# Two-layer graph network with mixture-of-experts feed-forward blocks over 6250 nodes

A Trainium2 kernel in Tile, and a series of changes to it. Each change is traced through the code, then its result is given.

The kernel runs three edge aggregations and two expert feed-forward blocks over 6250 nodes of 256 features and 100000 edges, with node rows kept in `X` and feature-major activations in `A` and `B`. Each `edge_pass` walks 782 columns of up to 128 edges: GpSimd gathers rows of a DRAM table, TensorE sums rows of equal target through a weighted equality matrix, and an accumulating indirect DMA adds the sums into one of four DRAM buffers picked by `c % NACC`. `first_of_equals` sends repeated targets of a column to spare rows from N upward, so the indices of one DMA are unique. `sums_dense` loads the four buffers in steps of at most 256 rows, adds them, transposes the result and multiplies it by a weight. Recorded accesses to tiles and DRAM tensors order the engines and DMAs; pools opened in `with` blocks reuse SBUF and PSUM after they close.

## The inputs

The reference program's inputs, by name, type and shape:

~~~text
x: float32 [6250, 256]
src: int32 [100000]
dst: int32 [100000]
edge_weight: float32 [100000]
L0_gnn_eps: float32 [1]
L0_gnn_W1: float32 [256, 256]
L0_gnn_b1: float32 [256]
L0_gnn_g1: float32 [256]
L0_gnn_be1: float32 [256]
L0_gnn_W2: float32 [256, 256]
L0_gnn_b2: float32 [256]
L0_gnn_g2: float32 [256]
L0_gnn_be2: float32 [256]
L0_ffn_Wr: float32 [256, 8]
L0_ffn_br: float32 [8]
L0_ffn_ln_g: float32 [8, 256]
L0_ffn_ln_b: float32 [8, 256]
L0_ffn_W1: float32 [8, 256, 1024]
L0_ffn_b1: float32 [8, 1024]
L0_ffn_W2: float32 [8, 1024, 256]
L0_ffn_b2: float32 [8, 256]
L1_gnn_c1_w1: float32 [256, 256]
L1_gnn_c1_b1: float32 [256]
L1_gnn_c1_w2: float32 [256, 256]
L1_gnn_c1_b2: float32 [256]
L1_gnn_c1_g: float32 [256]
L1_gnn_c1_b: float32 [256]
L1_gnn_bn1_g: float32 [256]
L1_gnn_bn1_b: float32 [256]
L1_gnn_c2_w1: float32 [256, 256]
L1_gnn_c2_b1: float32 [256]
L1_gnn_c2_w2: float32 [256, 256]
L1_gnn_c2_b2: float32 [256]
L1_gnn_c2_g: float32 [256]
L1_gnn_c2_b: float32 [256]
L1_gnn_bn2_g: float32 [256]
L1_gnn_bn2_b: float32 [256]
L1_ffn_sW1: float32 [256, 256]
L1_ffn_sb1: float32 [256]
L1_ffn_sW2: float32 [256, 128]
L1_ffn_sb2: float32 [128]
L1_ffn_sW3: float32 [128, 256]
L1_ffn_sb3: float32 [256]
L1_ffn_eW1: float32 [4, 256, 128]
L1_ffn_eb1: float32 [4, 128]
L1_ffn_eW2: float32 [4, 128, 64]
L1_ffn_eb2: float32 [4, 64]
L1_ffn_eW3: float32 [4, 64, 256]
L1_ffn_eb3: float32 [4, 256]
L1_ffn_gW: float32 [256, 4]
L1_ffn_gb: float32 [4]
~~~

## The kernel

This version passes the check below.

~~~python
from contextlib import ExitStack
import concourse.bass as bass
import concourse.tile as tile
from concourse import mybir
from concourse._compat import with_exitstack
F32 = mybir.dt.float32
I32 = mybir.dt.int32
AF = mybir.ActivationFunctionType
OP = mybir.AluOpType
AX = mybir.AxisListType
PSUM = bass.MemoryType.PSUM
P = 128
N = 6250
D = 256
KD = D // P
E = 100000
NT = (N + P - 1) // P
TG = 7
NG = NT // TG
BT = 4
TB = BT * P
SB = 2
NACC = 4
NROW = 6400
EC = E // P
ER = E - EC * P
NC = EC + (1 if ER else 0)
EG = 46
X0 = 8
H0 = 1024
X1 = 4
BNC = 250
EPS = 1e-5
VECS = [
    ("L0_gnn_b1", 2), ("L0_gnn_g1", 2), ("L0_gnn_be1", 2),
    ("L0_gnn_b2", 2), ("L0_gnn_g2", 2), ("L0_gnn_be2", 2),
    ("L1_gnn_c1_b2", 2), ("L1_gnn_c1_g", 2), ("L1_gnn_c1_b", 2),
    ("L1_gnn_bn1_g", 2), ("L1_gnn_bn1_b", 2),
    ("L1_gnn_c2_b2", 2), ("L1_gnn_c2_g", 2), ("L1_gnn_c2_b", 2),
    ("L1_gnn_bn2_g", 2), ("L1_gnn_bn2_b", 2),
    ("L0_ffn_ln_g", 2 * X0), ("L0_ffn_ln_b", 2 * X0), ("L0_ffn_b1", 8 * X0),
    ("L1_ffn_sb1", 2), ("L1_ffn_sb2", 1), ("L1_ffn_eb1", X1),
]
VAT, NV = {}, 0
for _n, _k in VECS:
    VAT[_n] = NV
    NV += _k
def rows_of(t):
    return min(P, N - t * P)
@with_exitstack
def gnn_ffn_kernel(ctx: ExitStack, tc: tile.TileContext, a: dict, out: bass.AP):
    nc = tc.nc
    def dram(name, rows):
        return nc.dram_tensor(name, (rows, D), F32, kind="Internal").ap()
    tables = [dram(f"table{i}", N) for i in range(3)]
    accs = [[dram(f"acc{i}_{k}", NROW) for k in range(NACC)] for i in range(3)]
    const = ctx.enter_context(tc.tile_pool(name="const", bufs=1))
    big = ctx.enter_context(tc.tile_pool(name="big", bufs=1))
    small = ctx.enter_context(tc.tile_pool(name="small", bufs=3))
    X = big.tile([P, NT, D], F32, name="X")
    A = big.tile([P, KD, N], F32, name="A")
    def load_edges(ap, name, dt):
        t = const.tile([P, NC], dt, name=name)
        if ER:
            nc.gpsimd.memset(t[:, EC:], 0)
        nc.sync.dma_start(t[:, :EC], ap[:EC * P].rearrange("(p c) -> p c", p=P))
        if ER:
            nc.sync.dma_start(t[:ER, EC:], ap[EC * P:].rearrange("(p c) -> p c", c=1))
        return t
    def load_groups(g):
        t0, t1 = g * TG, (g + 1) * TG
        full = [t for t in range(t0, t1) if rows_of(t) == P]
        nc.sync.dma_start(X[:, t0:t0 + len(full), :],
                          a["x"][t0 * P:(t0 + len(full)) * P].rearrange("(t p) d -> p t d", p=P))
        for t in range(t0 + len(full), t1):
            nc.sync.dma_start(X[:rows_of(t), t, :], a["x"][t * P:t * P + rows_of(t)])
    def store_group(table, src, g):
        t0, t1 = g * TG, (g + 1) * TG
        full = [t for t in range(t0, t1) if rows_of(t) == P]
        nc.sync.dma_start(table[t0 * P:(t0 + len(full)) * P].rearrange("(t p) d -> p t d", p=P),
                          src[:, :len(full), :])
        for t in range(t0 + len(full), t1):
            nc.sync.dma_start(table[t * P:t * P + rows_of(t)], src[:rows_of(t), t - t0, :])
    load_groups(0)
    s_i = load_edges(a["src"], "s_i", I32)
    d_i = load_edges(a["dst"], "d_i", I32)
    for g in range(1, NG):
        load_groups(g)
    w_e = load_edges(a["edge_weight"], "w_e", F32)
    vec = const.tile([P, NV], F32, name="vec")
    nc.sync.dma_start(vec, a["vecs"])
    def v(name, k=0):
        return vec[:, VAT[name] + k:VAT[name] + k + 1]
    jp = const.tile([P, P], I32, name="jp")
    nc.gpsimd.iota(jp, pattern=[[1, P]], base=0, channel_multiplier=-1)
    ident = const.tile([P, P], F32, name="ident")
    nc.vector.tensor_scalar(ident, jp, 0.0, None, op0=OP.is_equal)
    before = const.tile([P, P], F32, name="before")
    nc.vector.tensor_scalar(before, jp, 0.0, None, op0=OP.is_lt)
    spare_i = const.tile([P, 1], I32, name="spare_i")
    nc.gpsimd.iota(spare_i, pattern=[[1, 1]], base=N, channel_multiplier=1)
    spare = const.tile([P, 1], F32, name="spare")
    nc.vector.tensor_copy(spare, spare_i)
    ones = const.tile([1, P], F32, name="ones")
    nc.gpsimd.memset(ones, 1.0)
    eps_c = const.tile([P, 1], F32, name="eps_c")
    nc.gpsimd.memset(eps_c, EPS)
    zero = const.tile([P, D], F32, name="zero")
    nc.gpsimd.memset(zero, 0.0)
    geps = const.tile([P, 1], F32, name="geps")
    e_ap = a["L0_gnn_eps"]
    nc.sync.dma_start(geps, bass.AP(tensor=e_ap.tensor, offset=e_ap.offset, ap=[[0, P], [1, 1]]))
    nc.vector.tensor_scalar(geps, geps, 1.0, None, op0=OP.add)
    t_f = const.tile([P, NC], F32, name="t_f")
    idx = const.tile([P, NC], I32, name="idx")
    def clear(i, src, first=0, t0=0, t1=NROW // P):
        for k in range(first, NACC):
            nc.sync.dma_start(accs[i][k].rearrange("(p t) d -> p t d", p=P)[:, t0:t1, :],
                              src[:, None, :].to_broadcast([P, t1 - t0, D]))
    def weight(pool, name, shape, src, **kw):
        t = pool.tile(shape, F32, name=name, **kw)
        nc.sync.dma_start(t, src)
        return t
    def square(pool, name):
        return weight(pool, name, [P, KD, D], a[name].rearrange("(k p) m -> p k m", p=P))
    def row(pool, name):
        n = a[name].shape[0]
        return weight(pool, name, [1, n], a[name].rearrange("(o n) -> o n", o=1))
    def ln_stats(tiles):
        n = len(tiles)
        mv = small.tile([P, TG, 2], F32, name="ln_mv")
        if any(t.shape[0] < P for t in tiles):
            nc.vector.memset(mv, 1.0)
        for i, t in enumerate(tiles):
            r = t.shape[0]
            st = small.tile([P, 6], F32, name="ln_st")
            nc.vector.bn_stats(st[:r], t)
            nc.vector.bn_aggr(mv[:r, i, :], st[:r])
        rstd = small.tile([P, TG], F32, name="ln_rstd")
        nc.scalar.activation(rstd[:, :n], mv[:, :n, 1], AF.Sqrt, bias=eps_c)
        nc.vector.reciprocal(rstd[:, :n], rstd[:, :n])
        return mv, rstd
    def ln_apply(dst, src, mv, rstd, i):
        r = src.shape[0]
        nc.vector.tensor_scalar(dst, src, mv[:r, i, 0:1], rstd[:r, i:i + 1],
                                op0=OP.subtract, op1=OP.mult)
    def x_tiles(g):
        return [X[:rows_of(t), t, :] for t in range(g * TG, (g + 1) * TG)]
    def to_features(psum, dst, src):
        r = src.shape[0]
        tp = psum.tile([P, KD, P], F32, name="tp")
        for k in range(KD):
            nc.tensor.transpose(tp[:, k, :r], src[:, k * P:(k + 1) * P], ident[:r, :r])
        nc.scalar.copy(dst, tp[:, :, :r])
    def bn_coeffs(Z, gamma, beta, k):
        st = small.tile([P, N // BNC, 6], F32, name="bn_st", bufs=2)
        for i in range(N // BNC):
            nc.vector.bn_stats(st[:, i, :], Z[:, k, i * BNC:(i + 1) * BNC])
        mv = small.tile([P, 2], F32, name="bn_mv")
        nc.vector.bn_aggr(mv, st.rearrange("p c s -> p (c s)"))
        sc = small.tile([P, 1], F32, name="bn_sc")
        nc.scalar.activation(sc, mv[:, 1:2], AF.Sqrt, bias=eps_c)
        nc.vector.reciprocal(sc, sc)
        nc.vector.tensor_tensor(sc, sc, gamma, OP.mult)
        sh = small.tile([P, 1], F32, name="bn_sh")
        nc.vector.tensor_tensor(sh, mv[:, 0:1], sc, OP.mult)
        nc.vector.tensor_tensor(sh, beta, sh, OP.subtract)
        return sc, sh
    def pieces(step):
        return [(n0, min(step, N - n0)) for n0 in range(0, N, step)]
    def bn_relu(Z, g, b, residual=None):
        for k in range(KD):
            sc, sh = bn_coeffs(Z, v(g, k), v(b, k), k)
            for n0, n in pieces(3 * TB):
                z = Z[:, k, n0:n0 + n]
                if residual is None:
                    nc.scalar.activation(z, z, AF.Relu, bias=sh, scale=sc)
                else:
                    nc.vector.scalar_tensor_tensor(z, z, sc, residual[:, k, n0:n0 + n],
                                                   op0=OP.mult, op1=OP.add)
                    nc.scalar.activation(z, z, AF.Relu, bias=sh)
    def add_bias(dst, ps, bias, turn):
        if turn % 2:
            nc.vector.tensor_scalar(dst, ps, bias, None, op0=OP.add)
        else:
            nc.scalar.activation(dst, ps, AF.Identity, bias=bias)
    def dense(psum, W, rhs, dst, bias, n):
        for m in range(KD):
            ps = psum.tile([P, TB], F32, name="dense")
            for k in range(KD):
                nc.tensor.matmul(ps[:, :n], W[:, k, m * P:(m + 1) * P], rhs(k),
                                 start=(k == 0), stop=(k == KD - 1))
            add_bias(dst(m), ps[:, :n], v(bias, m), m)
    def first_of_equals(c0, c1, psum, work):
        n = c1 - c0
        ct = work.tile([P, EG], F32, name="ct")
        for q0 in range(c0, c1, 4):
            qs = range(q0, min(q0 + 4, c1))
            pt = psum.tile([P, 4, P], F32, name="pt")
            for c in qs:
                nc.tensor.transpose(pt[:, c - q0, :], t_f[:, c:c + 1].to_broadcast([P, P]), ident)
            for c in qs:
                scr = work.tile([P, P], F32, name="scr")
                nc.vector.scalar_tensor_tensor(scr, pt[:, c - q0, :], t_f[:, c:c + 1], before,
                                               op0=OP.is_equal, op1=OP.mult,
                                               accum_out=ct[:, c - c0:c - c0 + 1])
        off = work.tile([P, EG], F32, name="off")
        tf = t_f[:, c0:c1]
        nc.vector.tensor_scalar(off[:, :n], tf, float(N), None, op0=OP.is_ge)
        nc.vector.tensor_tensor(ct[:, :n], ct[:, :n], off[:, :n], OP.add)
        nc.vector.tensor_scalar(ct[:, :n], ct[:, :n], 0.0, None, op0=OP.is_gt)
        nc.vector.tensor_scalar(off[:, :n], tf, spare, -1.0, op0=OP.subtract, op1=OP.mult)
        nc.vector.tensor_tensor(off[:, :n], off[:, :n], ct[:, :n], OP.mult)
        nc.vector.tensor_tensor(idx[:, c0:c1], off[:, :n], tf, OP.add)
    def edge_pass(i, source, target=None):
        prepare = target is not None
        if prepare:
            nc.vector.tensor_copy(t_f, target)
        with tc.tile_pool(name=f"eg{i}", bufs=10) as gp, tc.tile_pool(name=f"ew{i}", bufs=4) as wp, \
                tc.tile_pool(name=f"ept{i}", bufs=3, space=PSUM) as ptp, \
                tc.tile_pool(name=f"epm{i}", bufs=4, space=PSUM) as pmp:
            if prepare:
                first_of_equals(0, min(EG, NC), ptp, wp)
            for e0 in range(0, NC, EG):
                e1 = min(NC, e0 + EG)
                if i + 1 < len(accs):
                    z = wp.tile([P, D], F32, name="z")
                    nc.vector.memset(z, 0.0)
                    step = -(-(NROW // P) * EG // NC)
                    z0 = e0 // EG * step
                    if z0 < NROW // P:
                        clear(i + 1, z, t0=z0, t1=min(z0 + step, NROW // P))
                if prepare and e1 < NC:
                    first_of_equals(e1, min(e1 + EG, NC), ptp, wp)
                for q0 in range(e0, e1, 4):
                    pt = ptp.tile([P, 4, P], F32, name="pt")
                    for c in range(q0, min(q0 + 4, e1)):
                        r = P if c < EC else ER
                        g = gp.tile([P, D], F32, name="g")
                        nc.gpsimd.indirect_dma_start(
                            out=g[:r], out_offset=None, in_=tables[i],
                            in_offset=bass.IndirectOffsetOnAxis(ap=source[:r, c:c + 1], axis=0))
                        nc.tensor.transpose(pt[:r, c - q0, :r], t_f[:r, c:c + 1].to_broadcast([r, r]),
                                            ident[:r, :r])
                        sw = wp.tile([P, P], F32, name="sw")
                        nc.vector.tensor_scalar(sw[:r, :r], pt[:r, c - q0, :r], t_f[:r, c:c + 1],
                                                w_e[:r, c:c + 1], op0=OP.is_equal, op1=OP.mult)
                        pm = pmp.tile([P, D], F32, name="pm")
                        nc.tensor.matmul(pm[:r], sw[:r, :r], g[:r], start=True, stop=True)
                        m = gp.tile([P, D], F32, name="m")
                        nc.scalar.copy(m[:r], pm[:r])
                        nc.gpsimd.indirect_dma_start(
                            out=accs[i][c % NACC],
                            out_offset=bass.IndirectOffsetOnAxis(ap=idx[:r, c:c + 1], axis=0),
                            in_=m[:r], in_offset=None, compute_op=OP.add)
    def sums_dense(i, W, Z, bias):
        with tc.tile_pool(name=f"sd{i}", bufs=2) as sp, \
                tc.tile_pool(name=f"sdt{i}", bufs=3, space=PSUM) as tpp, \
                tc.tile_pool(name=f"sdp{i}", bufs=4, space=PSUM) as pp:
            for n0, n in pieces(TB):
                hT = sp.tile([P, KD, TB], F32, name="hT")
                for c0 in range(0, n, SB * P):
                    q = min(SB, (n - c0 + P - 1) // P)
                    cn = min(n - c0, q * P)
                    r0 = n0 + c0
                    parts = []
                    for k in range(NACC):
                        s = sp.tile([P, SB, D], F32, name=f"s{k}")
                        nc.sync.dma_start(
                            s[:, :q, :],
                            accs[i][k][r0:r0 + q * P].rearrange("(t p) d -> p t d", p=P))
                        parts.append(s)
                    for x, y in ((0, 1), (2, 3), (0, 2)):
                        nc.vector.tensor_tensor(parts[x][:, :q, :], parts[x][:, :q, :],
                                                parts[y][:, :q, :], OP.add)
                    tp = tpp.tile([P, KD, SB * P], F32, name="tp")
                    for k in range(KD):
                        for t in range(q):
                            nc.tensor.transpose(tp[:, k, t * P:(t + 1) * P],
                                                parts[0][:, t, k * P:(k + 1) * P], ident)
                    nc.scalar.copy(hT[:, :, c0:c0 + cn], tp[:, :, :cn])
                dense(pp, W, lambda k: hT[:, k, :n], lambda m: Z[:, m, n0:n0 + n], bias, n)
    def add_back(Z, name):
        with tc.tile_pool(name=name, bufs=3, space=PSUM) as pp:
            for t in range(NT):
                r = rows_of(t)
                ps = pp.tile([P, D], F32, name="back")
                for k in range(KD):
                    nc.tensor.transpose(ps[:r, k * P:(k + 1) * P], Z[:, k, t * P:t * P + r], ident)
                nc.vector.tensor_tensor(X[:r, t, :], X[:r, t, :], ps[:r], OP.add)
    def softmax(T, n):
        mx = small.tile([P, NT], F32, name="sm_mx", bufs=1)
        nc.vector.tensor_reduce(mx, T, AX.X, OP.max)
        nc.vector.tensor_tensor(T, T, mx[:, :, None].to_broadcast([P, NT, n]), OP.subtract)
        nc.scalar.activation(T, T, AF.Exp)
        nc.vector.tensor_reduce(mx, T, AX.X, OP.add)
        nc.vector.reciprocal(mx, mx)
        nc.vector.tensor_tensor(T, T, mx[:, :, None].to_broadcast([P, NT, n]), OP.mult)
    def top2(pool, T, n):
        rank = pool.tile([P, NT, n], F32, name="rank")
        nc.vector.memset(rank, 0.0)
        gt = pool.tile([P, NT, n], F32, name="gt")
        for j in range(n):
            one = T[:, :, j:j + 1]
            nc.vector.tensor_tensor(gt[:, :, :j + 1], one.to_broadcast([P, NT, j + 1]),
                                    T[:, :, :j + 1], OP.is_gt)
            if j + 1 < n:
                nc.vector.tensor_tensor(gt[:, :, j + 1:], one.to_broadcast([P, NT, n - j - 1]),
                                        T[:, :, j + 1:], OP.is_ge)
            nc.vector.tensor_tensor(rank, rank, gt, OP.add)
        nc.vector.tensor_scalar(rank, rank, 2.0, None, op0=OP.is_lt)
        return rank
    def normalize(T, sel, n):
        nc.vector.tensor_tensor(T, T, sel, OP.mult)
        sm = small.tile([P, NT], F32, name="nm_sm", bufs=1)
        nc.vector.tensor_reduce(sm, T, AX.X, OP.add)
        nc.vector.reciprocal(sm, sm)
        nc.vector.tensor_tensor(T, T, sm[:, :, None].to_broadcast([P, NT, n]), OP.mult)
    with tc.tile_pool(name="ln0", bufs=2) as lp:
        for g in range(NG):
            mv, rstd = ln_stats(x_tiles(g))
            xn = lp.tile([P, TG, D], F32, name="xn")
            own = lp.tile([P, TG, D], F32, name="own")
            for i, x in enumerate(x_tiles(g)):
                r = x.shape[0]
                ln_apply(xn[:r, i, :], x, mv, rstd, i)
                nc.scalar.activation(own[:r, i, :], xn[:r, i, :], AF.Copy, scale=geps[:r])
            store_group(tables[0], xn, g)
            store_group(accs[0][0], own, g)
        clear(0, zero, first=1)
        rest = NROW - N
        nc.sync.dma_start(accs[0][0][N:N + P], zero)
        nc.sync.dma_start(accs[0][0][N + P:NROW], zero[:rest - P])
    edge_pass(0, d_i, s_i)
    with tc.tile_pool(name="b0", bufs=1) as bp:
        w01, w02 = square(bp, "L0_gnn_W1"), square(bp, "L0_gnn_W2")
        B = bp.tile([P, KD, N], F32, name="B")
        sums_dense(0, w01, A, "L0_gnn_b1")
        bn_relu(A, "L0_gnn_g1", "L0_gnn_be1")
        with tc.tile_pool(name="g0p", bufs=4, space=PSUM) as pp:
            for n0, n in pieces(TB):
                dense(pp, w02, lambda k: A[:, k, n0:n0 + n], lambda m: B[:, m, n0:n0 + n],
                      "L0_gnn_b2", n)
        bn_relu(B, "L0_gnn_g2", "L0_gnn_be2")
        add_back(B, "back0")
    with tc.tile_pool(name="f0c", bufs=1) as fc, tc.tile_pool(name="f0w", bufs=2) as fw:
        wr = weight(fc, "wr", [P, KD, X0], a["L0_ffn_Wr"].rearrange("(k p) e -> p k e", p=P))
        br = row(fc, "L0_ffn_br")
        b2 = weight(fc, "fb2", [X0, D], a["L0_ffn_b2"])
        G = fc.tile([P, NT, X0], F32, name="G")
        nc.vector.memset(G, 0.0)
        with tc.tile_pool(name="f0x", bufs=2) as xp, \
                tc.tile_pool(name="f0t", bufs=4, space=PSUM) as tpp, \
                tc.tile_pool(name="f0l", bufs=2, space=PSUM) as plp:
            for g in range(NG):
                mv, rstd = ln_stats(x_tiles(g))
                xt = xp.tile([P, TG, D], F32, name="xt")
                tiles = []
                for i, x in enumerate(x_tiles(g)):
                    r = x.shape[0]
                    tiles.append(xt[:r, i, :])
                    ln_apply(tiles[i], x, mv, rstd, i)
                mv, rstd = ln_stats(tiles)
                for i, x in enumerate(tiles):
                    r, t = x.shape[0], g * TG + i
                    xT = xp.tile([P, KD, P], F32, name="xT")
                    to_features(tpp, xT[:, :, :r], x)
                    pl = plp.tile([P, X0], F32, name="pl")
                    for k in range(KD):
                        nc.tensor.matmul(pl[:r], xT[:, k, :r], wr[:, k, :], start=(k == 0), stop=False)
                    nc.tensor.matmul(pl[:r], ones[:, :r], br, start=False, stop=True)
                    nc.vector.tensor_copy(G[:r, t, :], pl[:r])
                    xn = xp.tile([P, D], F32, name="xn")
                    ln_apply(xn[:r], x, mv, rstd, i)
                    to_features(tpp, A[:, :, t * P:t * P + r], xn[:r])
            softmax(G, X0)
            sel = top2(xp, G, X0)
            normalize(G, sel, X0)
            for t in range(NT):
                r = rows_of(t)
                tp = tpp.tile([P, KD, P], F32, name="tp")
                nc.tensor.transpose(tp[:X0, 0, :r], G[:r, t, :], ident[:r, :r])
                gT = xp.tile([X0, P], F32, name="gT")
                nc.scalar.copy(gT[:, :r], tp[:X0, 0, :r])
                tb = tpp.tile([P, D], F32, name="tp")
                nc.tensor.matmul(tb[:r], gT[:, :r], b2, start=True, stop=True)
                nc.vector.tensor_tensor(X[:r, t, :], X[:r, t, :], tb[:r], OP.add)
        with tc.tile_pool(name="f0", bufs=2) as fp, \
                tc.tile_pool(name="f0h", bufs=4, space=PSUM) as ph, \
                tc.tile_pool(name="f0y", bufs=4, space=PSUM) as py:
            MH = H0 // P
            for e in range(X0):
                we1 = weight(fw, "we1", [P, KD, H0], a["L0_ffn_W1"][e].rearrange("(k p) m -> p k m", p=P))
                we2 = weight(fw, "we2", [P, MH, D], a["L0_ffn_W2"][e].rearrange("(m p) d -> p m d", p=P))
                for n0, n in pieces(TB):
                    xe = fp.tile([P, KD, TB], F32, name="xe")
                    for k in range(KD):
                        nc.vector.tensor_scalar(xe[:, k, :n], A[:, k, n0:n0 + n],
                                                v("L0_ffn_ln_g", e * KD + k), v("L0_ffn_ln_b", e * KD + k),
                                                op0=OP.mult, op1=OP.add)
                    hT = fp.tile([P, MH, TB], F32, name="hT")
                    for m in range(MH):
                        ps = ph.tile([P, TB], F32, name="ph")
                        for k in range(KD):
                            nc.tensor.matmul(ps[:, :n], we1[:, k, m * P:(m + 1) * P], xe[:, k, :n],
                                             start=(k == 0), stop=(k == KD - 1))
                        nc.scalar.activation(hT[:, m, :n], ps[:, :n], AF.Gelu,
                                             bias=v("L0_ffn_b1", e * MH + m))
                    for q in range((n + P - 1) // P):
                        t = n0 // P + q
                        r = rows_of(t)
                        ps = py.tile([P, D], F32, name="py")
                        for m in range(MH):
                            nc.tensor.matmul(ps[:r], hT[:, m, q * P:q * P + r], we2[:, m, :],
                                             start=(m == 0), stop=(m == MH - 1))
                        nc.vector.scalar_tensor_tensor(X[:r, t, :], ps[:r], G[:r, t, e:e + 1], X[:r, t, :],
                                                       op0=OP.mult, op1=OP.add)
    with tc.tile_pool(name="g1w", bufs=1) as gw, tc.tile_pool(name="b1", bufs=1) as bp:
        c11, c12 = square(gw, "L1_gnn_c1_w1"), square(gw, "L1_gnn_c1_w2")
        c21, c22 = square(gw, "L1_gnn_c2_w1"), square(gw, "L1_gnn_c2_w2")
        r11, r21 = row(gw, "L1_gnn_c1_b1"), row(gw, "L1_gnn_c2_b1")
        B = bp.tile([P, KD, N], F32, name="B")
        def tile_hidden(pool, psum, table, Z, W, bias, g):
            hs = pool.tile([P, TG, D], F32, name="hs")
            for i in range(TG):
                t = g * TG + i
                r = rows_of(t)
                ps = psum.tile([P, D], F32, name="hid")
                for k in range(KD):
                    nc.tensor.matmul(ps[:r], Z[:, k, t * P:t * P + r], W[:, k, :], start=(k == 0), stop=False)
                nc.tensor.matmul(ps[:r], ones[:, :r], bias, start=False, stop=True)
                nc.scalar.activation(hs[:r, i, :], ps[:r], AF.Relu)
            store_group(table, hs, g)
        with tc.tile_pool(name="g1x", bufs=2) as xp, \
                tc.tile_pool(name="g1t", bufs=3, space=PSUM) as tpp, \
                tc.tile_pool(name="g1p", bufs=3, space=PSUM) as pp:
            for g in range(NG):
                mv, rstd = ln_stats(x_tiles(g))
                for i, x in enumerate(x_tiles(g)):
                    r, t = x.shape[0], g * TG + i
                    xn = xp.tile([P, D], F32, name="xn")
                    ln_apply(xn[:r], x, mv, rstd, i)
                    to_features(tpp, A[:, :, t * P:t * P + r], xn[:r])
                tile_hidden(xp, pp, tables[1], A, c11, r11, g)
        edge_pass(1, s_i, d_i)
        sums_dense(1, c12, B, "L1_gnn_c1_b2")
        bn_relu(B, "L1_gnn_c1_g", "L1_gnn_c1_b")
        bn_relu(B, "L1_gnn_bn1_g", "L1_gnn_bn1_b")
        with tc.tile_pool(name="g2x", bufs=2) as xp, tc.tile_pool(name="g2p", bufs=4, space=PSUM) as pp:
            for g in range(NG):
                tile_hidden(xp, pp, tables[2], B, c21, r21, g)
        edge_pass(2, s_i)
        sums_dense(2, c22, B, "L1_gnn_c2_b2")
        bn_relu(B, "L1_gnn_c2_g", "L1_gnn_c2_b")
        bn_relu(B, "L1_gnn_bn2_g", "L1_gnn_bn2_b", residual=A)
        add_back(B, "back1")
    with tc.tile_pool(name="f1w", bufs=1) as fw, tc.tile_pool(name="f1", bufs=2) as fp:
        sw1 = weight(fw, "sw1", [P, KD, D], a["L1_ffn_sW1"].rearrange("(k p) m -> p k m", p=P))
        sw2 = weight(fw, "sw2", [P, KD, P], a["L1_ffn_sW2"].rearrange("(k p) m -> p k m", p=P))
        sw3 = weight(fw, "sw3", [P, D], a["L1_ffn_sW3"])
        ew1 = weight(fw, "ew1", [P, X1 * KD, P], a["L1_ffn_eW1"].rearrange("e (k p) m -> p (e k) m", p=P))
        ew2 = weight(fw, "ew2", [P, X1, 64], a["L1_ffn_eW2"].rearrange("e p m -> p e m"))
        ew3 = weight(fw, "ew3", [64, X1, D], a["L1_ffn_eW3"].rearrange("e p m -> p e m"))
        gw = weight(fw, "gw", [P, KD, X1], a["L1_ffn_gW"].rearrange("(k p) e -> p k e", p=P))
        gb = row(fw, "L1_ffn_gb")
        eb2 = weight(fw, "eb2", [64, X1], a["eb2_cols"])
        b3 = fw.tile([X1 + 1, D], F32, name="b3")
        nc.sync.dma_start(b3[:X1], a["L1_ffn_eb3"])
        nc.sync.dma_start(b3[X1:], a["L1_ffn_sb3"].rearrange("(o n) -> o n", o=1))
        G = fw.tile([P, NT, X1], F32, name="G1")
        nc.vector.memset(G, 0.0)
        G5 = fw.tile([P, NT, X1 + 1], F32, name="G5")
        with tc.tile_pool(name="f1x", bufs=2) as xp, \
                tc.tile_pool(name="f1t", bufs=4, space=PSUM) as tpp, \
                tc.tile_pool(name="f1l", bufs=2, space=PSUM) as plp:
            for g in range(NG):
                mv, rstd = ln_stats(x_tiles(g))
                for i, x in enumerate(x_tiles(g)):
                    r, t = x.shape[0], g * TG + i
                    xn = xp.tile([P, D], F32, name="xn")
                    ln_apply(xn[:r], x, mv, rstd, i)
                    to_features(tpp, A[:, :, t * P:t * P + r], xn[:r])
                    pl = plp.tile([P, X1], F32, name="pl")
                    for k in range(KD):
                        nc.tensor.matmul(pl[:r], A[:, k, t * P:t * P + r], gw[:, k, :],
                                         start=(k == 0), stop=False)
                    nc.tensor.matmul(pl[:r], ones[:, :r], gb, start=False, stop=True)
                    nc.vector.tensor_copy(G[:r, t, :], pl[:r])
            softmax(G, X1)
            sel = top2(xp, G, X1)
            mx = small.tile([P, NT], F32, name="sm_mx", bufs=1)
            nc.vector.tensor_reduce(mx, G, AX.X, OP.max)
            nc.vector.tensor_tensor(G, G, mx[:, :, None].to_broadcast([P, NT, X1]), OP.subtract)
            nc.scalar.activation(G, G, AF.Exp)
            normalize(G, sel, X1)
            nc.vector.memset(G5, 1.0)
            nc.vector.tensor_copy(G5[:, :, :X1], G)
        with tc.tile_pool(name="f1h", bufs=4, space=PSUM) as ph, \
                tc.tile_pool(name="f1y", bufs=4, space=PSUM) as py:
            for n0, n in pieces(TB):
                xb = lambda k: A[:, k, n0:n0 + n]
                s1 = fp.tile([P, KD, TB], F32, name="s1")
                for m in range(KD):
                    ps = ph.tile([P, TB], F32, name="ph")
                    for k in range(KD):
                        nc.tensor.matmul(ps[:, :n], sw1[:, k, m * P:(m + 1) * P], xb(k),
                                         start=(k == 0), stop=(k == KD - 1))
                    nc.scalar.activation(s1[:, m, :n], ps[:, :n], AF.Relu, bias=v("L1_ffn_sb1", m))
                h1 = fp.tile([P, X1, TB], F32, name="h1")
                for e in range(X1):
                    ps = ph.tile([P, TB], F32, name="ph")
                    for k in range(KD):
                        nc.tensor.matmul(ps[:, :n], ew1[:, e * KD + k, :], xb(k),
                                         start=(k == 0), stop=(k == KD - 1))
                    nc.scalar.activation(h1[:, e, :n], ps[:, :n], AF.Relu, bias=v("L1_ffn_eb1", e))
                s2 = fp.tile([P, TB], F32, name="s2")
                ps = ph.tile([P, TB], F32, name="ph")
                for k in range(KD):
                    nc.tensor.matmul(ps[:, :n], sw2[:, k, :], s1[:, k, :n],
                                     start=(k == 0), stop=(k == KD - 1))
                nc.scalar.activation(s2[:, :n], ps[:, :n], AF.Relu, bias=v("L1_ffn_sb2"))
                h2 = fp.tile([64, X1, TB], F32, name="h2")
                for e in range(X1):
                    ps = ph.tile([P, TB], F32, name="ph")
                    nc.tensor.matmul(ps[:64, :n], ew2[:, e, :], h1[:, e, :n], start=True, stop=True)
                    nc.scalar.activation(h2[:, e, :n], ps[:64, :n], AF.Relu, bias=eb2[:, e:e + 1])
                for q in range((n + P - 1) // P):
                    t = n0 // P + q
                    r = rows_of(t)
                    at = slice(q * P, q * P + r)
                    tp = py.tile([P, D], F32, name="py")
                    nc.tensor.transpose(tp[:X1 + 1, :r], G5[:r, t, :], ident[:r, :r])
                    gT = fp.tile([X1 + 1, P], F32, name="gT")
                    nc.scalar.copy(gT[:, :r], tp[:X1 + 1, :r])
                    ps = py.tile([P, D], F32, name="py")
                    nc.tensor.matmul(ps[:r], s2[:, at], sw3, start=True, stop=False)
                    nc.tensor.matmul(ps[:r], gT[:, :r], b3, start=False, stop=True)
                    nc.vector.tensor_tensor(X[:r, t, :], X[:r, t, :], ps[:r], OP.add)
                    for e in range(X1):
                        ps = py.tile([P, D], F32, name="py")
                        nc.tensor.matmul(ps[:r], h2[:, e, at], ew3[:, e, :], start=True, stop=True)
                        nc.vector.scalar_tensor_tensor(X[:r, t, :], ps[:r], G[:r, t, e:e + 1], X[:r, t, :],
                                                       op0=OP.mult, op1=OP.add)
                    if r < P:
                        nc.sync.dma_start(out[t * P:t * P + r], X[:r, t, :])
                if n == TB:
                    t0 = n0 // P
                    nc.sync.dma_start(out[n0:n0 + n].rearrange("(t p) d -> p t d", p=P),
                                      X[:, t0:t0 + BT, :])
_INS = [
    "x", "src", "dst", "edge_weight", "L0_gnn_eps", "L0_gnn_W1", "L0_gnn_W2",
    "L0_ffn_Wr", "L0_ffn_br", "L0_ffn_W1", "L0_ffn_W2", "L0_ffn_b2",
    "L1_gnn_c1_w1", "L1_gnn_c1_b1", "L1_gnn_c1_w2", "L1_gnn_c2_w1", "L1_gnn_c2_b1", "L1_gnn_c2_w2",
    "L1_ffn_sW1", "L1_ffn_sW2", "L1_ffn_sW3", "L1_ffn_sb3",
    "L1_ffn_eW1", "L1_ffn_eW2", "L1_ffn_eW3", "L1_ffn_eb3", "L1_ffn_gW", "L1_ffn_gb",
]
def kernel(**inputs):
    import numpy as _np
    import concourse.bacc as _bacc
    import concourse.tile as _tile
    from concourse import mybir as _mybir
    from concourse.bass_utils import run_bass_kernel_spmd as _run
    nc = _bacc.Bacc("TRN2", target_bir_lowering=False, num_devices=1)
    given = {name: _np.asarray(inputs[name]) for name in _INS}
    given["vecs"] = _np.concatenate([_np.asarray(inputs[n]).reshape(-1, P).T for n, _ in VECS], axis=1)
    given["eb2_cols"] = _np.asarray(inputs["L1_ffn_eb2"]).T
    arrays, args = {}, {}
    for name, arr in given.items():
        arr = _np.ascontiguousarray(arr)
        arrays[f"in_{name}_dram"] = arr
        args[name] = nc.dram_tensor(f"in_{name}_dram", arr.shape, _mybir.dt.from_np(arr.dtype),
                                    kind="ExternalInput").ap()
    out = nc.dram_tensor("out_0_dram", (N, D), F32, kind="ExternalOutput").ap()
    with _tile.TileContext(nc) as tc:
        gnn_ffn_kernel(tc, args, out)
    r = _run(nc, [arrays], core_ids=[0])
    return r.results[0]["out_0_dram"]
~~~

## The check

Each version is built for the chip and then run in the instruction-level simulator with its race detector on. The run must end, and the outputs must be finite and agree with the reference within bounds. A version can fail by a data race (a PSUM bank conflict among them), a semaphore race, a deadlock, NaN or inf, wrong values, a read of memory that it has not written, or a refusal by the build. The simulator fills memory that was never written with NaN and refuses most reads of bytes that still belong to an earlier tile. Tile gives a tile its slot at its first write; tiles of one tag take their slots in the order in which the code first writes them, while other ready work may be reordered; a deadlock over slots is found when the kernel is built.

## Change 1, to the kernel above

~~~diff
--- before.py
+++ after.py
@@ -327,7 +327,6 @@
                 nc.scalar.activation(own[:r, i, :], xn[:r, i, :], AF.Copy, scale=geps[:r])
             store_group(tables[0], xn, g)
             store_group(accs[0][0], own, g)
-        clear(0, zero, first=1)
         rest = NROW - N
         nc.sync.dma_start(accs[0][0][N:N + P], zero)
         nc.sync.dma_start(accs[0][0][N + P:NROW], zero[:rest - P])
~~~

The change deletes the call `clear(0, zero, first=1)` that followed the `ln0` loop and keeps the two stores into the tail rows of `accs[0][0]`. Two things are to be checked: whether every row of `accs[0][1]` to `accs[0][3]` holds zero before `edge_pass(0, d_i, s_i)` accumulates into it, and whether every accumulator row that `sums_dense(0, ...)` loads has been written by then.

`store_group(accs[0][0], own, g)` writes rows 0 to 6249 of buffer 0, and the two tail stores write its rows 6250 to 6377 and 6378 to 6399. The remaining writer of `accs[0]` is the indirect store with `out=accs[i][c % NACC]`, which reaches buffers 0 to 3. The `clear(i + 1, z, ...)` inside the pass names `accs[1]` when `i` is 0. Buffers 1 to 3 therefore hold the NaN fill when pass 0 starts.

That store carries `compute_op=OP.add`, and the Trainium skill's page "DMA: Bandwidth & Descriptors" states that an accumulate reads its destination and writes it later. In `accs[0][2]` the 195 columns with `c % NACC` equal to 2 add to NaN and write NaN back. Rows that no index names keep the fill.

`sums_dense(0, w01, A, "L0_gnn_b1")` loads `accs[i][k][r0:r0 + q * P]`, 256 rows in a full step and row 6271 last. For buffer 0 all those rows are written. For `accs[0][2]` every loaded value is NaN.

Verdict: it produces NaN or inf.

Result: the version produced NaN or inf.

~~~text
NonfiniteError: acc0_2 has 65536 nan elements, 100%
~~~

## Change 2, to the kernel above

~~~diff
--- before.py
+++ after.py
@@ -113,10 +113,10 @@
     nc.vector.tensor_scalar(geps, geps, 1.0, None, op0=OP.add)
     t_f = const.tile([P, NC], F32, name="t_f")
     idx = const.tile([P, NC], I32, name="idx")
-    def clear(i, src, first=0, t0=0, t1=NROW // P):
+    def clear(i, first=0):
         for k in range(first, NACC):
-            nc.sync.dma_start(accs[i][k].rearrange("(p t) d -> p t d", p=P)[:, t0:t1, :],
-                              src[:, None, :].to_broadcast([P, t1 - t0, D]))
+            nc.sync.dma_start(accs[i][k].rearrange("(p t) d -> p t d", p=P),
+                              zero[:, None, :].to_broadcast([P, NROW // P, D]))
     def weight(pool, name, shape, src, **kw):
         t = pool.tile(shape, F32, name=name, **kw)
         nc.sync.dma_start(t, src)
@@ -223,13 +223,6 @@
                 first_of_equals(0, min(EG, NC), ptp, wp)
             for e0 in range(0, NC, EG):
                 e1 = min(NC, e0 + EG)
-                if i + 1 < len(accs):
-                    z = wp.tile([P, D], F32, name="z")
-                    nc.vector.memset(z, 0.0)
-                    step = -(-(NROW // P) * EG // NC)
-                    z0 = e0 // EG * step
-                    if z0 < NROW // P:
-                        clear(i + 1, z, t0=z0, t1=min(z0 + step, NROW // P))
                 if prepare and e1 < NC:
                     first_of_equals(e1, min(e1 + EG, NC), ptp, wp)
                 for q0 in range(e0, e1, 4):
@@ -316,6 +309,7 @@
         nc.vector.tensor_reduce(sm, T, AX.X, OP.add)
         nc.vector.reciprocal(sm, sm)
         nc.vector.tensor_tensor(T, T, sm[:, :, None].to_broadcast([P, NT, n]), OP.mult)
+    clear(0, first=1)
     with tc.tile_pool(name="ln0", bufs=2) as lp:
         for g in range(NG):
             mv, rstd = ln_stats(x_tiles(g))
@@ -327,11 +321,11 @@
                 nc.scalar.activation(own[:r, i, :], xn[:r, i, :], AF.Copy, scale=geps[:r])
             store_group(tables[0], xn, g)
             store_group(accs[0][0], own, g)
-        clear(0, zero, first=1)
         rest = NROW - N
         nc.sync.dma_start(accs[0][0][N:N + P], zero)
         nc.sync.dma_start(accs[0][0][N + P:NROW], zero[:rest - P])
     edge_pass(0, d_i, s_i)
+    clear(1)
     with tc.tile_pool(name="b0", bufs=1) as bp:
         w01, w02 = square(bp, "L0_gnn_W1"), square(bp, "L0_gnn_W2")
         B = bp.tile([P, KD, N], F32, name="B")
@@ -415,6 +409,7 @@
                                              start=(m == 0), stop=(m == MH - 1))
                         nc.vector.scalar_tensor_tensor(X[:r, t, :], ps[:r], G[:r, t, e:e + 1], X[:r, t, :],
                                                        op0=OP.mult, op1=OP.add)
+    clear(2)
     with tc.tile_pool(name="g1w", bufs=1) as gw, tc.tile_pool(name="b1", bufs=1) as bp:
         c11, c12 = square(gw, "L1_gnn_c1_w1"), square(gw, "L1_gnn_c1_w2")
         c21, c22 = square(gw, "L1_gnn_c2_w1"), square(gw, "L1_gnn_c2_w2")
~~~

The change replaces the piecewise clearing inside `edge_pass` with whole-buffer calls `clear(1)` and `clear(2)` and moves `clear(0, first=1)` ahead of the `ln0` block; all three read the constant tile `zero`. Two things are to be checked: whether each buffer of `accs` is initialized over all NROW rows before the `edge_pass` that accumulates into it, and whether `zero` is written before the first `clear` and stays zero through the last.

`clear(0, first=1)` writes buffers 1 to 3 of `accs[0]`. Buffer 0 gets rows 0 to 6249 from `store_group(accs[0][0], own, g)` and its last 150 rows from the two tail stores of 128 and 22 rows. `clear(1)` stands between `edge_pass(0, d_i, s_i)` and `edge_pass(1, s_i, d_i)`, and `clear(2)` stands ahead of the `g1w` block that holds `edge_pass(2, s_i)`; with `first=0` both loop over all four buffers. The view `"(p t) d -> p t d"` covers 128 x 50 = 6400 rows, each once. The accumulating stores touch the same DRAM tensors, so they wait for these writes, and each buffer is initialized before its pass.

`zero` is a `[P, D]` tile of `const`, a pool with `bufs=1` that stays open to the end. `nc.gpsimd.memset(zero, 0.0)` writes it above the definition of `clear`. The clears and the tail stores use it as a DMA source, with 50 repeats of each partition's 256 values in a clear. The read-after-write on the tile puts the memset ahead of `clear(0, first=1)`, and the zeros last through `clear(2)`.

Verdict: it passes the check.

Result: the version passed the check.

## Change 3, on top of change 2

~~~diff
--- before.py
+++ after.py
@@ -409,7 +409,6 @@
                                              start=(m == 0), stop=(m == MH - 1))
                         nc.vector.scalar_tensor_tensor(X[:r, t, :], ps[:r], G[:r, t, e:e + 1], X[:r, t, :],
                                                        op0=OP.mult, op1=OP.add)
-    clear(2)
     with tc.tile_pool(name="g1w", bufs=1) as gw, tc.tile_pool(name="b1", bufs=1) as bp:
         c11, c12 = square(gw, "L1_gnn_c1_w1"), square(gw, "L1_gnn_c1_w2")
         c21, c22 = square(gw, "L1_gnn_c2_w1"), square(gw, "L1_gnn_c2_w2")
~~~

The change deletes the call `clear(2)` that stood between the first feed-forward block and the `g1w` block. Two things are to be checked: whether every row of the four `accs[2]` buffers holds zero before `edge_pass(2, s_i)` accumulates into it, and whether `sums_dense(2, ...)` loads only rows of `accs[2]` that have been written.

In the version it starts from, `clear(0, first=1)` names `accs[0]`, `clear(1)` names `accs[1]` and `clear(2)` names `accs[2]`. With the last call deleted, the one writer of `accs[2]` is the indirect store of `edge_pass(2, s_i)`, `out=accs[i][c % NACC]` with `compute_op=OP.add`. That store needs the old row as an operand: it fetches it, adds `m[:r]` and writes the sum. All 6400 rows of each buffer still hold the NaN fill. In `accs[2][0]` the 196 columns with `c % NACC` equal to 0 turn NaN plus a finite row into NaN, and the rows outside their indices stay as filled. No row of the four buffers is zero at the start of the pass.

`sums_dense(2, c22, B, "L1_gnn_c2_b2")` starts with `r0` = 0 and `q` = 2, so the load for `k` = 0 takes rows 0 to 255 of `accs[2][0]`. A row there was either never written or written as NaN by the accumulate. The whole load is NaN.

Verdict: it produces NaN or inf.

Result: the version produced NaN or inf.

~~~text
NonfiniteError: acc2_0 has 65536 nan elements, 100%
~~~

## Change 4, on top of change 2

~~~diff
--- before.py
+++ after.py
@@ -337,7 +337,8 @@
                       "L0_gnn_b2", n)
         bn_relu(B, "L0_gnn_g2", "L0_gnn_be2")
         add_back(B, "back0")
-    with tc.tile_pool(name="f0c", bufs=1) as fc, tc.tile_pool(name="f0w", bufs=2) as fw:
+    with tc.tile_pool(name="f0c", bufs=1) as fc, tc.tile_pool(name="f0w", bufs=2) as fw, \
+            tc.tile_pool(name="f0", bufs=2) as fp:
         wr = weight(fc, "wr", [P, KD, X0], a["L0_ffn_Wr"].rearrange("(k p) e -> p k e", p=P))
         br = row(fc, "L0_ffn_br")
         b2 = weight(fc, "fb2", [X0, D], a["L0_ffn_b2"])
@@ -379,8 +380,7 @@
                 tb = tpp.tile([P, D], F32, name="tp")
                 nc.tensor.matmul(tb[:r], gT[:, :r], b2, start=True, stop=True)
                 nc.vector.tensor_tensor(X[:r, t, :], X[:r, t, :], tb[:r], OP.add)
-        with tc.tile_pool(name="f0", bufs=2) as fp, \
-                tc.tile_pool(name="f0h", bufs=4, space=PSUM) as ph, \
+        with tc.tile_pool(name="f0h", bufs=4, space=PSUM) as ph, \
                 tc.tile_pool(name="f0y", bufs=4, space=PSUM) as py:
             MH = H0 // P
             for e in range(X0):
~~~

The change opens the pool `f0` together with `f0c` and `f0w`, so that it is open while `f0x` is open too. Two things are to be checked: whether `f0` and `f0x` fit together in a partition's usable SBUF beside `X`, `A`, `const`, `small`, `f0c` and `f0w`, and whether `xe` and `hT` occupy bytes that no live tile holds.

`f0` holds `xe` of 2 x 512 floats and `hT` of 8 x 512 floats, 20480 bytes per partition, and `bufs=2` makes 40960. `f0x` holds `xt` 7168, `xT` 1024, `xn` 1024, `rank` 1568, `gt` 1568 and `gT` 512 bytes, which doubled is 25728. Open beside them are `X` with 50176 bytes, `A` with 50000, `f0w` with 2 x 16384 = 32768, and the five 782-word tiles `s_i`, `d_i`, `w_e`, `t_f` and `idx` with 15640.

These alone come to 215272 bytes, before `f0c`, `small` and the rest of `const`. The Trainium skill's page "SBUF — State Buffer" gives about 208 KiB usable per partition, 212992 bytes. In the version it starts from, `f0x` closes before `f0` opens, so the 40960 and the 25728 bytes never count together. Now `f0` is already held when `f0x` asks for its space.

`xe` and `hT` have two slots each inside the region of `f0`, which no other open pool shares, so their bytes are sound. The build stops at `f0x` for lack of room.

Verdict: the build refuses it.

Result: the version was refused by the build.

~~~text
ValueError: Not enough space for pool "f0x" with 25.125 kb per partition, max_allocated=0 in MemoryType.SB. There was 14.125 kb per partition left
  Pool allocated at kernel.py:347
  line 570, in kernel: gnn_ffn_kernel(tc, args, out)
~~~

## Change 5, on top of change 2

~~~diff
--- before.py
+++ after.py
@@ -111,8 +111,9 @@
     e_ap = a["L0_gnn_eps"]
     nc.sync.dma_start(geps, bass.AP(tensor=e_ap.tensor, offset=e_ap.offset, ap=[[0, P], [1, 1]]))
     nc.vector.tensor_scalar(geps, geps, 1.0, None, op0=OP.add)
-    t_f = const.tile([P, NC], F32, name="t_f")
-    idx = const.tile([P, NC], I32, name="idx")
+    d_f = const.tile([P, NC], F32, name="d_f")
+    nc.vector.tensor_copy(d_f, d_i)
+    idx = d_i
     def clear(i, first=0):
         for k in range(first, NACC):
             nc.sync.dma_start(accs[i][k].rearrange("(p t) d -> p t d", p=P),
@@ -191,6 +192,7 @@
                 nc.tensor.matmul(ps[:, :n], W[:, k, m * P:(m + 1) * P], rhs(k),
                                  start=(k == 0), stop=(k == KD - 1))
             add_bias(dst(m), ps[:, :n], v(bias, m), m)
+    cnt = const.tile([P, EG], F32, name="cnt")
     def first_of_equals(c0, c1, psum, work):
         n = c1 - c0
         ct = work.tile([P, EG], F32, name="ct")
@@ -198,24 +200,21 @@
             qs = range(q0, min(q0 + 4, c1))
             pt = psum.tile([P, 4, P], F32, name="pt")
             for c in qs:
-                nc.tensor.transpose(pt[:, c - q0, :], t_f[:, c:c + 1].to_broadcast([P, P]), ident)
+                nc.tensor.transpose(pt[:, c - q0, :], d_f[:, c:c + 1].to_broadcast([P, P]), ident)
             for c in qs:
                 scr = work.tile([P, P], F32, name="scr")
-                nc.vector.scalar_tensor_tensor(scr, pt[:, c - q0, :], t_f[:, c:c + 1], before,
+                nc.vector.scalar_tensor_tensor(scr, pt[:, c - q0, :], d_f[:, c:c + 1], before,
                                                op0=OP.is_equal, op1=OP.mult,
                                                accum_out=ct[:, c - c0:c - c0 + 1])
         off = work.tile([P, EG], F32, name="off")
-        tf = t_f[:, c0:c1]
-        nc.vector.tensor_scalar(off[:, :n], tf, float(N), None, op0=OP.is_ge)
+        df = d_f[:, c0:c1]
+        nc.vector.tensor_scalar(off[:, :n], df, float(N), None, op0=OP.is_ge)
         nc.vector.tensor_tensor(ct[:, :n], ct[:, :n], off[:, :n], OP.add)
         nc.vector.tensor_scalar(ct[:, :n], ct[:, :n], 0.0, None, op0=OP.is_gt)
-        nc.vector.tensor_scalar(off[:, :n], tf, spare, -1.0, op0=OP.subtract, op1=OP.mult)
+        nc.vector.tensor_scalar(off[:, :n], df, spare, -1.0, op0=OP.subtract, op1=OP.mult)
         nc.vector.tensor_tensor(off[:, :n], off[:, :n], ct[:, :n], OP.mult)
-        nc.vector.tensor_tensor(idx[:, c0:c1], off[:, :n], tf, OP.add)
-    def edge_pass(i, source, target=None):
-        prepare = target is not None
-        if prepare:
-            nc.vector.tensor_copy(t_f, target)
+        nc.vector.tensor_tensor(idx[:, c0:c1], off[:, :n], df, OP.add)
+    def edge_pass(i, prepare):
         with tc.tile_pool(name=f"eg{i}", bufs=10) as gp, tc.tile_pool(name=f"ew{i}", bufs=4) as wp, \
                 tc.tile_pool(name=f"ept{i}", bufs=3, space=PSUM) as ptp, \
                 tc.tile_pool(name=f"epm{i}", bufs=4, space=PSUM) as pmp:
@@ -232,11 +231,11 @@
                         g = gp.tile([P, D], F32, name="g")
                         nc.gpsimd.indirect_dma_start(
                             out=g[:r], out_offset=None, in_=tables[i],
-                            in_offset=bass.IndirectOffsetOnAxis(ap=source[:r, c:c + 1], axis=0))
-                        nc.tensor.transpose(pt[:r, c - q0, :r], t_f[:r, c:c + 1].to_broadcast([r, r]),
+                            in_offset=bass.IndirectOffsetOnAxis(ap=s_i[:r, c:c + 1], axis=0))
+                        nc.tensor.transpose(pt[:r, c - q0, :r], d_f[:r, c:c + 1].to_broadcast([r, r]),
                                             ident[:r, :r])
                         sw = wp.tile([P, P], F32, name="sw")
-                        nc.vector.tensor_scalar(sw[:r, :r], pt[:r, c - q0, :r], t_f[:r, c:c + 1],
+                        nc.vector.tensor_scalar(sw[:r, :r], pt[:r, c - q0, :r], d_f[:r, c:c + 1],
                                                 w_e[:r, c:c + 1], op0=OP.is_equal, op1=OP.mult)
                         pm = pmp.tile([P, D], F32, name="pm")
                         nc.tensor.matmul(pm[:r], sw[:r, :r], g[:r], start=True, stop=True)
@@ -324,7 +323,7 @@
         rest = NROW - N
         nc.sync.dma_start(accs[0][0][N:N + P], zero)
         nc.sync.dma_start(accs[0][0][N + P:NROW], zero[:rest - P])
-    edge_pass(0, d_i, s_i)
+    edge_pass(0, True)
     clear(1)
     with tc.tile_pool(name="b0", bufs=1) as bp:
         w01, w02 = square(bp, "L0_gnn_W1"), square(bp, "L0_gnn_W2")
@@ -337,7 +336,8 @@
                       "L0_gnn_b2", n)
         bn_relu(B, "L0_gnn_g2", "L0_gnn_be2")
         add_back(B, "back0")
-    with tc.tile_pool(name="f0c", bufs=1) as fc, tc.tile_pool(name="f0w", bufs=2) as fw:
+    with tc.tile_pool(name="f0c", bufs=1) as fc, tc.tile_pool(name="f0w", bufs=2) as fw, \
+            tc.tile_pool(name="f0", bufs=2) as fp:
         wr = weight(fc, "wr", [P, KD, X0], a["L0_ffn_Wr"].rearrange("(k p) e -> p k e", p=P))
         br = row(fc, "L0_ffn_br")
         b2 = weight(fc, "fb2", [X0, D], a["L0_ffn_b2"])
@@ -379,8 +379,7 @@
                 tb = tpp.tile([P, D], F32, name="tp")
                 nc.tensor.matmul(tb[:r], gT[:, :r], b2, start=True, stop=True)
                 nc.vector.tensor_tensor(X[:r, t, :], X[:r, t, :], tb[:r], OP.add)
-        with tc.tile_pool(name="f0", bufs=2) as fp, \
-                tc.tile_pool(name="f0h", bufs=4, space=PSUM) as ph, \
+        with tc.tile_pool(name="f0h", bufs=4, space=PSUM) as ph, \
                 tc.tile_pool(name="f0y", bufs=4, space=PSUM) as py:
             MH = H0 // P
             for e in range(X0):
@@ -437,14 +436,14 @@
                     ln_apply(xn[:r], x, mv, rstd, i)
                     to_features(tpp, A[:, :, t * P:t * P + r], xn[:r])
                 tile_hidden(xp, pp, tables[1], A, c11, r11, g)
-        edge_pass(1, s_i, d_i)
+        edge_pass(1, False)
         sums_dense(1, c12, B, "L1_gnn_c1_b2")
         bn_relu(B, "L1_gnn_c1_g", "L1_gnn_c1_b")
         bn_relu(B, "L1_gnn_bn1_g", "L1_gnn_bn1_b")
         with tc.tile_pool(name="g2x", bufs=2) as xp, tc.tile_pool(name="g2p", bufs=4, space=PSUM) as pp:
             for g in range(NG):
                 tile_hidden(xp, pp, tables[2], B, c21, r21, g)
-        edge_pass(2, s_i)
+        edge_pass(2, False)
         sums_dense(2, c22, B, "L1_gnn_c2_b2")
         bn_relu(B, "L1_gnn_c2_g", "L1_gnn_c2_b")
         bn_relu(B, "L1_gnn_bn2_g", "L1_gnn_bn2_b", residual=A)
~~~

The change makes every `edge_pass` gather by `s_i` and match on `d_f`, builds `idx` once in the storage of `d_i`, and opens `f0` alongside `f0c` and `f0w`. Two things are to be checked: whether each pass, `edge_pass(0, True)` included, gathers and accumulates by the edge ends its layer requires, and whether `f0` and `f0x` fit in SBUF together with the other open pools.

In the version it starts from, `edge_pass(0, d_i, s_i)` gathers by `d_i` and matches on `s_i`. `edge_pass(0, True)` gathers by `s_i[:r, c:c + 1]` and matches on `d_f`, so layer 0 sums along reversed edges. Passes 1 and 2 keep their ends: `d_f` is copied from `d_i` before `idx` overwrites that storage. The reversal is a fault of values, which can appear only when the kernel runs; pool space is settled before that, in the build.

`f0` takes 2 x (4096 + 16384) = 40960 bytes per partition, and now stays open around `f0x`, which takes 2 x 12864 = 25728. `X` has 50176, `A` 50000 and `f0w` 32768. The 782-word tiles are now four, `s_i`, `d_i`, `w_e` and `d_f`, with 12512 bytes, and `f0c` has 64 + 32 + 1024 + 1568 = 2688. The sum is 214832 without `small` and the rest of `const`. The Trainium skill's page "SBUF — State Buffer" gives about 208 KiB usable, 212992 bytes. The 3128 bytes saved on one edge tile do not make room, and `f0x` cannot be placed.

Verdict: the build refuses it.

Result: the version was refused by the build.

~~~text
ValueError: Not enough space for pool "f0x" with 25.125 kb per partition, max_allocated=0 in MemoryType.SB. There was 17 kb per partition left
  Pool allocated at kernel.py:346
  line 569, in kernel: gnn_ffn_kernel(tc, args, out)
~~~
